# A change to a kernel

A Trainium2 kernel in raw Bass for eight cores. Each change is traced through the code before it is run; then its result is given, and at the end why.

## The inputs

From the reference program:

~~~python
kernel_name = 'mk_adaln_d1_jaxref_1024_b7b79e'
def setup_inputs(seed: int = 0):
    np.random.seed(seed)
    _w = jnp.asarray
    def _L0_attn_setup():
        import jax, jax.numpy as jnp
        import numpy as np
        HID = 1024
        HEADS = 16
        HEAD_DIM = HID // HEADS
        key = jax.random.key(seed)
        ks = jax.random.split(key, 6)
        N, S = (4, 4096)
        scale = 1.0 / np.sqrt(HID)
        return {'x': jax.random.normal(ks[0], (N, S, HID), dtype=jnp.float32), 'Wq': jax.random.normal(ks[1], (HID, HID), dtype=jnp.float32) * scale, 'Wk': jax.random.normal(ks[2], (HID, HID), dtype=jnp.float32) * scale, 'Wv': jax.random.normal(ks[3], (HID, HID), dtype=jnp.float32) * scale, 'Wo': jax.random.normal(ks[4], (HID, HID), dtype=jnp.float32) * scale, 'bo': jnp.zeros((HID,), dtype=jnp.float32)}
    _L0_attn_in = _L0_attn_setup()
    def _L0_ffn_setup():
        import jax, jax.numpy as jnp
        import numpy as np
        B, S, D, E, K = (4, 2048, 1024, 8, 2)
        EPS, W_THRES, TEMP = (0.0001, 0.1, 1.0)
        key = jax.random.key(seed)
        k1, k2, k3, k4, k5 = jax.random.split(key, 5)
        x = jax.random.normal(k1, (B, S, D), dtype=jnp.float32)
        gate_W = jax.random.normal(k2, (D, E), dtype=jnp.float32) * 0.02
        gate_b = jnp.zeros((E,), dtype=jnp.float32)
        expert_W = jax.random.normal(k3, (E, D, D), dtype=jnp.float32) * 0.02
        expert_b = jnp.zeros((E, D), dtype=jnp.float32)
        return {'x': x, 'gate_W': gate_W, 'gate_b': gate_b, 'expert_W': expert_W, 'expert_b': expert_b}
    _L0_ffn_in = _L0_ffn_setup()
    _L0_c = _w((lambda *s: np.random.randn(*s).astype(np.float32) * 0.05)(16, 1024))
    _L0_wmod = _w((lambda *s: np.random.randn(*s).astype(np.float32) * 0.05)(1024, 6 * 1024) * (1024 ** -0.5))
    _d = {
        "L0_attn_x": _L0_attn_in["x"],
        "L0_attn_Wq": _L0_attn_in["Wq"],
        "L0_attn_Wk": _L0_attn_in["Wk"],
        "L0_attn_Wv": _L0_attn_in["Wv"],
        "L0_attn_Wo": _L0_attn_in["Wo"],
        "L0_attn_bo": _L0_attn_in["bo"],
        "L0_ffn_gate_W": _L0_ffn_in["gate_W"],
        "L0_ffn_gate_b": _L0_ffn_in["gate_b"],
        "L0_ffn_expert_W": _L0_ffn_in["expert_W"],
        "L0_ffn_expert_b": _L0_ffn_in["expert_b"],
        "L0_c": _L0_c,
        "L0_wmod": _L0_wmod,
    }
    _x0 = _d["L0_attn_x"]
    _d["L0_attn_x"] = jax.random.normal(jax.random.fold_in(jax.random.key(seed), 1), (16, 2048, 1024), dtype=_x0.dtype)
    del _x0
    return _d
~~~

## The kernel

This version passes the check below. Parts that the changes do not touch are left out, as marked.

~~~python
import numpy as np
import concourse.bass as bass
import concourse.mybir as mybir
from concourse.bass_utils import run_bass_kernel_spmd
F32 = mybir.dt.float32
BF16 = mybir.dt.bfloat16
I32 = mybir.dt.int32
U8 = mybir.dt.uint8
AF = mybir.ActivationFunctionType
ALU = mybir.AluOpType
AX = mybir.AxisListType
HID = 1024
HEADS = 16
HD = 64
NCHUNK = 8
N_SEQ = 2
# ... lines 17 to 20 left out
SEQ = 2048
NT = SEQ // 128
NU = N_SEQ * NT
TRASH = 128
# ... lines 25 to 33 left out
NTH = [sum(1 for m, _ in ORDER[:i + 1] if m == n) for i, (n, _) in enumerate(ORDER)]
# ... lines 35 to 39 left out
MID = 8
RT_D, RT_M, RT_WT, RT_POS, RT_E, RT_OH, RT = 4, 10, 31, 37, 42, 42, 77
NXO = 3
# ... lines 43 to 50 stand in the diff
    return ap[:, 0:512], ap[:, 512:1024]
def build_program():
    nc = bass.Bass("TRN2", target_bir_lowering=False,
                   dynamic_dma_scratch_size=16384)
    def din(name, shape):
        return nc.dram_tensor(name, shape, F32, kind="ExternalInput").ap()
    dx = din("x", [N_SEQ * SEQ, HID])
    dwq = din("wq", [HID, HID])
    dwk = din("wk", [HID, HID])
# ... lines 60 to 67 left out
    dwmod = din("wmod", [HID, 6 * HID])
    did = din("ident", [128, 128])
    dcst = din("cst", [128, C_END])
    dtri = din("tri", [128, 128])
    dout = [nc.dram_tensor(f"out{n}", [TRASH + SEQ, HID], F32, kind="ExternalOutput").ap()
            for n in range(N_SEQ)]
    h2scr = [nc.dram_tensor(f"h2scr{n}", [TRASH + SEQ, HID], BF16).ap() for n in range(N_SEQ)]
    modscr = nc.dram_tensor("modscr", [N_SEQ * 6, HID], BF16).ap()
    def wview(d):
        return d.rearrange("(k p) f -> p k f", p=128)
# ... lines 78 to 80 left out
    def at(name, shape, dtype, off):
        return nc.alloc_sbuf_tensor_at(name, shape, dtype, offset=START + off).ap()
    W16 = 16384
    EXP = at("EXP", [128, NEXP, W16], U8, 0)
    WK = at("WK", [128, NCHUNK, HID], BF16, 0)
    WQ = at("WQ", [128, NCHUNK, HID], BF16, W16)
    WVT = at("WVT", [128, NCHUNK, HID], BF16, 2 * W16)
    WVP = [at("WVP0", [128, NCHUNK, HID], BF16, 3 * W16),
           at("WVP1", [128, NCHUNK, HID], BF16, W16)]
# ... lines 90 to 102 stand in the diff
    ball8 = at("ball8", [NEXP, HID], BF16, SC + 26624)
    ysb = [at("ysb0", [128, HID], F32, SC + 28672)]
    WO_AT = SC + 2 * W16
    WO = at("WO", [128, NCHUNK, HID], BF16, WO_AT)
    WOG = [at("WOG0", [128, NCHUNK, HID], BF16, 2 * W16), WO]
    G = at("G", [128, NCHUNK, HID], BF16, WO_AT)
    RE = WO_AT + W16
    xo = [at(f"xo{i}", [128, HID], F32, RE + 4096 * i) for i in range(NXO)]
    h2b = [at(f"h2b{i}", [128, HID], BF16, RE + 12288 + 2048 * i) for i in range(2)]
# ... lines 112 to 117 stand in the diff
            at("urow1", [33, HID], BF16, RE + 2048)]
    mrow = [at(f"mrow{i}", [N_SEQ, HID], F32, RE + 8192 + 4096 * i) for i in range(2)]
    mrowb = at("mrowb", [N_SEQ, HID], BF16, RE + 16384)
    tsb = [at(f"tsb{i}", [128, 512], BF16, RE + 18432 + 1024 * i) for i in range(2)]
    esb = at("esb", [128, 128], F32, RE + 22528)
    att = at("att", [16, 128], BF16, RE + 23040)
    e16 = at("e16", [16, 64], F32, RE + 23296)
    usum = at("usum", [128, NCHUNK, NT], F32, RE + 23552)
    ccol = at("ccol", [128, NCHUNK, N_SEQ], F32, RE + 24064)
    scol = at("scol", [128, NCHUNK, N_SEQ], F32, RE + 24128)
    ucol = at("ucol", [128, NCHUNK], F32, RE + 24192)
# ... lines 129 to 136 stand in the diff
        size = int(np.prod(shape[1:])) * (2 if dtype == BF16 else 4)
        a = at(name, shape, dtype, top)
        top += -(-size // 32) * 32
# ... lines 140 to 143 left out
    bog = [at("bog0", [1, HID], BF16, RE + 22528), borow]
    cst = place_at("consts", [128, C_END], F32)
# ... lines 146 to 148 left out
    onesb = place_at("onesb", [128, 128], BF16)
# ... lines 150 to 158 left out
    lnst = [place_at(f"lnst{i}", [128, 16], F32) for i in range(3)]
    ffst = lnst[0:2]
    bd8 = place_at("bd8", [128, 128], BF16)
    scw = at("scw", [128, NCHUNK, 65], BF16, top)
# ... lines 163 to 167 left out
    class Routing:
        def __init__(self, n, off):
# ... lines 170 to 174 left out
            self.S, self.P, self.W, self.K, self.R = [
# ... lines 176 to 190 left out
            assert self.off <= off + W16
# ... lines 192 to 194 left out
    RTS = [Routing(0, 7 * W16), Routing(1, WO_AT)]
    psA = nc.alloc_psum_tensor("psA", [128, 1024], F32).ap()
    psB = nc.alloc_psum_tensor("psB", [128, 1024], F32).ap()
    psC = nc.alloc_psum_tensor("psC", [128, 1024], F32).ap()
    psT = nc.alloc_psum_tensor("psT", [128, 1024], BF16).ap()
    psG = nc.alloc_psum_tensor("psG", [128, 512], F32).ap()
    psAB = (psA, psB)
    psR = ((psC[0:33, 512:1024], psG[0:33, :]), (psB[0:33, 0:512], psB[0:33, 512:1024]))
    psH = (psT, psC[:, 512:1024].bitcast(BF16))
    psL = (psG[:, 0:128], psC[:, 0:128])
    psM = (psT.bitcast(F32), psC)
    G_A = [(0, 0, 512, psA[:, 0:512], True), (0, 512, 1024, psA[:, 512:1024], True),
           (1, 128, 640, psB[:, 0:512], True), (1, 640, 1024, psB[:, 512:896], False),
           (7, 896, 1024, psB[:, 896:1024], True), (4, 512, 1024, psC[:, 0:512], True)]
    G_B = [(2, 256, 768, psC[:, 512:1024], True), (2, 768, 1024, psG[:, 0:256], False),
           (6, 768, 1024, psG[:, 256:512], True)]
    G_C = [(3, 384, 896, psA[:, 0:512], True), (3, 896, 1024, psA[:, 512:640], False),
           (5, 640, 1024, psA[:, 640:1024], True)]
    BANK_A = [(psA[:, 0:512], 0), (psA[:, 512:1024], None), (psB[:, 0:512], 0),
              (psB[:, 512:1024], 3), (psC[:, 0:512], 0)]
    BANK_B = [(psC[:, 512:1024], 0), (psG, 2)]
    BANK_C = [(psA[:, 0:512], 0), (psA[:, 512:1024], 1)]
    OUT_A = [(0, 0, 1024, psA), (1, 128, 1024, psB[:, 0:896]),
             (7, 896, 1024, psB[:, 896:1024]), (4, 512, 1024, psC[:, 0:512])]
    OUT_B = [(2, 256, 768, psC[:, 512:1024]), (2, 768, 1024, psG[:, 0:256]),
             (6, 768, 1024, psG[:, 256:512]), (3, 384, 1024, psA[:, 0:640]),
             (5, 640, 1024, psA[:, 640:1024])]
    def sem(name):
        return nc.alloc_semaphore(name)
    d_ct = sem("d_ct")
# ... lines 225 to 241 stand in the diff
    d_h2w = [sem(f"d_h2w{i}") for i in range(2)]
    d_ex = [sem(f"d_ex{e}") for e in range(NEXP)]
    d_bex = sem("d_bex")
    d_gb = [sem(f"d_gb{n}") for n in range(N_SEQ)]
    d_hg = [sem(f"d_hg{i}") for i in range(NHG)]
    d_y = [sem(f"d_y{n}") for n in range(N_SEQ)]
# ... lines 248 to 253 stand in the diff
    t_gb = sem("t_gb")
    t_gt = sem("t_gt")
    t_t = sem("t_t")
# ... lines 257 to 268 left out
    v_one = sem("v_one")
# ... lines 270 to 272 left out
    v_gm = sem("v_gm")
    v_rs = sem("v_rs")
    v_ln = sem("v_ln")
# ... lines 276 to 281 stand in the diff
    v_mid = sem("v_mid")
    v_fd = sem("v_fd")
    v_ga = sem("v_ga")
# ... lines 285 to 290 left out
    s_hr = sem("s_hr")
    s_r = sem("s_r")
    s_T = sem("s_T")
    s_g = sem("s_g")
# ... lines 295 to 299 left out
    s_h2 = sem("s_h2")
    s_T2 = sem("s_T2")
    s_gx = sem("s_gx")
# ... lines 303 to 330 stand in the diff
                    m = t.matmul(psR[n][h], scw[:, k, 32:65], halves(WK[:, k, :])[h],
                                 start=(k == 0), stop=(k == NCHUNK - 1))
# ... lines 333 to 339 stand in the diff
                    m = t.matmul(psR[n][h], scw[:, k, 0:33], halves(WQ[:, k, :])[h],
                                 start=(k == 0), stop=(k == NCHUNK - 1))
            m.then_inc(t_r, 1)
        def mod_row(j):
            W, done = {3: (WM3, d_wmj), 2: (WM4[0], d_wm4[0]), 4: (WM4[1], d_wm4[1]),
                       5: (WM0, d_wm5)}[j]
            t.wait_ge(done, 16)
            ps = halves(psC[0:N_SEQ, :])
            if j == 3:
                t.wait_ge(s_g, 2 * GE)
            elif j == 2:
                t.wait_ge(s_t, 4 * NCHUNK)
            elif j == 4:
                t.wait_ge(v_row, 2)
            else:
                t.wait_ge(v_fd, 16)
            if j in (3, 4):
                for c in range(NCHUNK):
                    for k in range(NCHUNK):
                        m = t.matmul(psC[:, 2 * c:2 * c + 2], W[:, k, 128 * c:128 * c + 128],
                                     csil[:, k, :], start=(k == 0), stop=(k == NCHUNK - 1))
                m.then_inc(t_row, 1)
                return
            for k in range(NCHUNK):
                for h in range(2):
                    m = t.matmul(ps[h], csil[:, k, :], W[:, k, 512 * h:512 * h + 512],
                                 start=(k == 0), stop=(k == NCHUNK - 1))
            m.then_inc(t_row, 1)
        def gate_shift():
            t.wait_ge(d_cst2, 4 * 16)
            t.wait_ge(v_row, 2)
            for n in range(N_SEQ):
                for k in range(NCHUNK):
                    m = t.matmul(psC[:, 512 + 8 * n:520 + 8 * n],
# ... lines 374 to 376 left out
        def turn(i):
            n, u = divmod(i, NT)
            t.wait_ge(s_hr, i + 1)
# ... lines 380 to 383 left out
            else:
                t.wait_ge(s_T, i)
            for k in range(NCHUNK):
                m = t.transpose(psT[:, 128 * k:128 * k + 128],
                                HR[:, u, 128 * k:128 * k + 128], id128[:])
            m.then_inc(t_T, 1)
        def gram(u, banks, blocks):
            if u == 0:
                for ps, pos in banks:
                    a = 512 if pos is None else 384 - 128 * pos
                    t.matmul(ps, id128[:], nid[:, a:a + 512], start=True, stop=False)
            for r, a, b, ps, last in blocks:
                m = t.matmul(ps, HR[:, u, 128 * r:128 * r + 128], HR[:, u, a:b],
                             start=False, stop=(u == NT - 1 and last))
            return m
        def gram_first(i):
            n, u = divmod(i, NT)
            t.wait_ge(s_hr, i + 1)
            if i == 0:
                t.wait_ge(v_nid, 3)
            elif u == 0:
                t.wait_ge(s_g, GE)
            m = gram(u, BANK_A, G_A)
            if u == NT - 1:
                m.then_inc(t_ga, 1)
# ... lines 409 to 415 stand in the diff
                gram(u, BANK_B, G_B)
            if c == 0:
                t.wait_ge(s_g, GE * n + 1)
            for u in us:
                gram(u, BANK_C, G_C).then_inc(t_gb, 1)
        def gram_turn(n, g):
            i = NCHUNK - 2 - g
            if g == 0:
                t.wait_ge(s_g, GE * (n + 1))
            if n == 0:
                t.wait_ge(s_T, NT + g + 1)
# ... lines 427 to 434 left out
        def gk(n, w):
            i, h = NCHUNK - 1 - w // 2, w % 2
            x = 2 * NCHUNK * n + w
            ps = halves(psC)[1] if n == 0 else halves(psC)[w % 2]
            if w == 0:
                t.wait_ge(s_g, GE * (n + 1))
                t.wait_ge(v_a, NCHUNK * (n + 1))
                t.wait_ge(s_r, 6 * (n + 1))
                if n:
                    t.wait_ge(v_row, 1)
            elif n == 0:
                t.wait_ge(s_t, w)
            elif w >= 2:
                t.wait_ge(s_t, x - 1)
            if i < NCHUNK - 1 and h == 0:
                t.wait_ge(s_gt, (NCHUNK - 1) * n + NCHUNK - 1 - i)
            for j in range(NCHUNK):
                t.matmul(ps, G[:, j, 128 * i:128 * i + 128], halves(AK[n][:, j, :])[h],
                         start=(j == 0), stop=False)
            t.matmul(ps, idS[:], halves(AK[n][:, i, :])[h], start=False, stop=False)
            t.matmul(ps, urow[n][0:1, 128 * i:128 * i + 128], halves(prow[n][0:1, :])[h],
                     start=False, stop=True).then_inc(t_t, 1)
        def energy(n, w):
            i, h = NCHUNK - 1 - w // 2, w % 2
            t.wait_ge(s_t, 2 * NCHUNK * n + w + 1)
            for b in range(4):
                c = 512 * h + 128 * b
                m = t.matmul(psG[:, 0:128], WQ[:, i, c:c + 128],
                             tsb[w % 2][:, 128 * b:128 * b + 128],
                             start=(w == 0 and b == 0), stop=False)
            m.then_inc(t_e, 1)
        def energy_rows(n):
            for b in range(NCHUNK):
                m = t.matmul(psG[:, 0:128], urow[n][32:33, 128 * b:128 * b + 128],
# ... lines 469 to 471 left out
        def mid_sel(n):
            if n == 0:
                t.wait_ge(s_T, NU)
# ... lines 475 to 485 left out
        def fold(n, k):
            ps = (psB, psC)[n]
            if k == 0:
                t.wait_ge(v_mid, MID * (n + 1))
                if n == 0:
                    t.wait_ge(d_wvt, 16)
                    t.wait_ge(s_g, GE + 3)
# ... lines 493 to 498 left out
        def values(n, v):
            c, h = VALUES[n][v]
            ps = psAB[v % 2] if n == 0 else psC
# ... lines 502 to 504 left out
            if n == 0:
                if v < 2:
                    t.wait_ge(s_g, 2 * GE)
# ... lines 508 to 519 left out
        def output(i):
            n, a = divmod(i, NT)
            ps = psAB[i % 2]
# ... lines 523 to 547 left out
        def gate(i):
            n, u = divmod(i, NT)
            t.wait_ge(s_T2, i + 1)
            if u == 0:
# ... lines 552 to 554 left out
                else:
                    t.wait_ge(s_v, NU)
# ... lines 557 to 560 left out
        def ranks(n):
            t.wait_ge(v_rt, RT * n + RT_M)
            rM2 = RTS[n].M.rearrange("p u e -> p (u e)")
            t.matmul(psG[:, 128:256], trib[:], rM2, start=True, stop=True)
            t.matmul(psG[:, 256:384], onesb[:], rM2, start=True,
                     stop=True).then_inc(t_wt, 1)
        def table(n, c):
            t.wait_ge(v_rt, RT * n + RT_OH + 4 * (c + 1))
            r = RTS[n]
            for i in range(4):
                m = t.matmul(psG[:, 384:384 + 2 * NJ], r.oh[c % 2][:, i, :],
# ... lines 572 to 589 left out
        def turn3(i):
            if i >= 2:
                t.wait_ge(s_ht, i - 1)
            elif i == 0:
                t.wait_ge(s_T2, NU)
# ... lines 595 to 599 left out
        def expert(i, pieces):
# ... lines 601 to 608 left out
            if i < 2:
                t.wait_ge(v_x1, X1 * NU)
# ... lines 611 to 613 left out
            for w in range(16):
                k, h = divmod(w, 2)
                t.matmul(halves(y)[h], hgT[i % 3][:, k, :], pieces[w][0],
# ... lines 617 to 619 left out
            for h in range(2):
                m = t.matmul(halves(y)[h], eone[n][0:NEXP, j:j + 1].to_broadcast([NEXP, 128]),
                             halves(ball8)[h], start=False, stop=True)
# ... lines 623 to 657 stand in the diff
            elif c == 2:
                q_row(1)
        mid_att(0)
        mod_row(3)
        for w in range(NT):
            if w % 2 == 0 and w // 2 < NCHUNK - 1:
                gram_turn(1, w // 2)
            gk(1, w)
            if w:
                energy(1, w - 1)
            if w % 2:
                fold(0, w // 2)
        energy(1, NT - 1)
        energy_rows(1)
        mod_row(2)
        mod_row(4)
        gate_shift()
        for v in range(NT):
# ... lines 676 to 682 left out
            if v == 13:
                mod_row(5)
        for a in range(NU + 3):
            if a == 20:
                ranks(0)
            if a < NU:
# ... lines 689 to 691 left out
            if 2 <= a < NU + 2:
# ... lines 693 to 712 left out
    def dve(v):
        def cc(a, n):
            return cst[:, a:a + n]
        def bc(ap, k, shape):
            return ap.unsqueeze(k).to_broadcast(shape)
        def by_channel():
            for j, (to, ps) in enumerate(((scol, psG), (ccol, psC[:, 512:1024]))):
# ... lines 720 to 752 stand in the diff
                v.tensor_scalar(AK[n][:, k, :], WK[:, k, :], ccol[:, k, n:n + 1], None,
                                ALU.mult).then_inc(v_a, 1)
# ... lines 755 to 761 stand in the diff
        def mod_row(j):
            ps = psC[0:N_SEQ, :]
            v.wait_ge(t_row, (3, 2, 4, 5).index(j) + 1)
            if j == 5:
                v.wait_ge(d_modw, 16)
            cols = psC[:, 0:16].rearrange("p (k n) -> p k n", n=N_SEQ)
            if j == 3:
                v.tensor_copy(shift, cols).then_inc(v_col, 1)
                v.tensor_copy(shiftb, cols).then_inc(v_row, 1)
            elif j == 4:
# ... lines 772 to 778 stand in the diff
                v.scalar_tensor_tensor(mrow[0], mrow[1], 2.0, ps,
                                       ALU.mult, ALU.mult).then_inc(v_rs, 1)
                v.wait_ge(v_rs, b + 2)
                v.tensor_scalar_max(mrow[0], mrow[0], 0.25).then_inc(v_rs, 1)
                v.wait_ge(v_rs, b + 3)
                v.scalar_tensor_tensor(mrowb, mrow[1], 2.0, mrow[0],
                                       ALU.mult, ALU.mult).then_inc(v_row, 1)
        def gates():
            v.wait_ge(d_cst2, 4 * 16)
            v.wait_ge(v_row, 3)
            for n in range(N_SEQ):
                v.tensor_tensor(gatem[n], gatew,
                                scale[:, :, n:n + 1].to_broadcast([128, NCHUNK, NEXP]),
                                ALU.mult).then_inc(v_gm, 1)
            v.wait_ge(t_gm, 1)
            for n in range(N_SEQ):
                v.tensor_tensor(gbm[n], psC[:, 512 + 8 * n:520 + 8 * n], gbrep,
# ... lines 796 to 803 stand in the diff
                v.bn_stats(c[:, 6 * h:6 * h + 6], halves(x)[h]).then_inc(v_ln, 1)
            v.wait_ge(v_ln, b + 2)
# ... lines 806 to 808 left out
        def ln_factors(i):
            c = lnst[i % 3]
# ... lines 811 to 813 left out
            v.tensor_scalar(c[:, 13:14], c[:, 12:13], c[:, 15:16], -1.0,
                            ALU.mult, ALU.mult).then_inc(v_f, 1)
        def energies(n):
            b = MID * n
            v.wait_ge(t_e, NE * (n + 1))
            if n == 0:
                v.wait_ge(d_cst, 16)
            else:
                v.wait_ge(t_sel, 1)
            v.tensor_tensor(esb, psG[:, 0:128], cc(C_DIAG, 128), ALU.mult).then_inc(v_mid, 1)
# ... lines 824 to 836 left out
            v.tensor_scalar(att.rearrange("p (l b) -> p l b", l=8),
                            bc(e16[:, 32:48], 1, [16, 8, 16]), e16[:, 18:19], None,
                            ALU.mult).then_inc(v_mid, 1)
        def block_diagonal(n):
# ... lines 841 to 843 left out
            v.tensor_tensor(bd8, psM[n][:, 0:128], cc(C_DIAG, 128), ALU.mult).then_inc(v_mid, 1)
        def folded(n, k):
# ... lines 846 to 848 left out
            v.tensor_copy(WVP[n][:, k, :].rearrange("p (a d) -> p a d", a=HEADS),
                          (psB, psC)[n].rearrange("p (d a) -> p a d", a=HEADS)).then_inc(v_fd, 1)
        def gate_weights(n):
# ... lines 852 to 859 left out
            for m8 in range(NCHUNK):
                v.tensor_tensor(WOG[n][:, m8, :], WO[:, m8, :], garep[n],
                                ALU.mult).then_inc(v_ga, 1)
            v.tensor_tensor(bog[n], borow, garep[n][0:1, :], ALU.mult).then_inc(v_ga, 1)
        def out_tile(i):
# ... lines 865 to 875 left out
            for h in range(2):
                v.bn_stats(c[:, 6 * h:6 * h + 6], halves(x)[h]).then_inc(v_x1, 1)
# ... lines 878 to 881 left out
        def out_factors(i):
# ... lines 883 to 886 left out
            v.tensor_scalar(c[:, 13:14], c[:, 12:13], c[:, 15:16], -1.0,
                            ALU.mult, ALU.mult).then_inc(v_nm, 1)
        U8 = [128, NT, NEXP]
        U88 = [128, NT, NEXP, NEXP]
        def choose(n):
# ... lines 892 to 895 left out
            if n == 0:
                v.wait_ge(d_cst2, 4 * 16)
                v.wait_ge(t_v, NU)
            else:
                v.wait_ge(t_o, NU)
                v.wait_ge(v_rt, b)
            v.tensor_tensor(r.S, psL[n].rearrange("p (u e) -> p u e", u=NT),
                            bc(gbm[n], 1, U8), ALU.add).then_inc(v_rt, 1)
# ... lines 904 to 912 left out
            v.tensor_tensor(r.B[1].rearrange("p (u g) -> p u g", u=NT),
                            r.B[1].rearrange("p (u g) -> p u g", u=NT),
                            bc(cc(C_TRI, 64), 1, [128, NT, 64]), ALU.mult).then_inc(v_rt, 1)
# ... lines 916 to 921 left out
        def weigh(n):
# ... lines 923 to 930 left out
            v.tensor_tensor(r.P, r.P, bc(r.n, 2, U8), ALU.mult).then_inc(v_rt, 1)
# ... lines 932 to 934 left out
            v.tensor_tensor(r.P, r.P, r.M, ALU.mult).then_inc(v_rt, 1)
# ... lines 936 to 940 left out
            v.scalar_tensor_tensor(r.W, r.P, 0.5, bc(r.n, 2, U8),
                                   ALU.mult, ALU.mult).then_inc(v_rt, 1)
# ... lines 943 to 946 left out
            v.tensor_tensor(r.Q2, r.Q, bc(r.W, 1, [128, 2, NT, NEXP]),
                            ALU.mult).then_inc(v_rt, 1)
# ... lines 949 to 951 left out
        def place(n):
# ... lines 953 to 957 left out
            v.tensor_copy(r.T, psG[:, 256:384].rearrange("p (u e) -> p e u", u=NT)).then_inc(v_rt, 1)
            v.wait_ge(v_rt, b + 23)
            v.tensor_tensor_scan(r.I.rearrange("p e u -> p (e u)"), cc(C_RST, 128),
                                 r.T.rearrange("p e u -> p (e u)"), 0.0,
                                 ALU.mult, ALU.add).then_inc(v_rt, 1)
# ... lines 963 to 970 left out
            v.tensor_tensor_scan(cum, cc(C_ONE, NEXP), cnt, 0.0, ALU.mult, ALU.add).then_inc(v_rt, 1)
# ... lines 972 to 974 left out
            v.scalar_tensor_tensor(r.I, bc(bas, 2, EM), 128.0, r.T,
                                   ALU.mult, ALU.add).then_inc(v_rt, 1)
            v.wait_ge(v_rt, b + 30)
            v.tensor_tensor(r.R, psG[:, 128:256].rearrange("p (u e) -> p u e", u=NT),
                            r.I.rearrange("p e u -> p u e"), ALU.add).then_inc(v_rt, 1)
            v.wait_ge(v_rt, b + 31)
            v.tensor_tensor(r.Q2, r.Q, bc(r.R, 1, [128, 2, NT, NEXP]),
                            ALU.mult).then_inc(v_rt, 1)
# ... lines 983 to 986 left out
            v.tensor_scalar(r.pos, r.slot, 1.0 / 128, -63.5 / 128, ALU.mult,
                            ALU.add).then_inc(v_rt, 1)
# ... lines 989 to 991 left out
            v.tensor_scalar(r.j, r.pos, -2.0 ** 23, 128.0, ALU.add,
                            ALU.mult).then_inc(v_rt, 1)
# ... lines 994 to 1001 left out
            v.tensor_scalar_min(r.E, r.E, float(NEXP - 1)).then_inc(v_rt, 1)
            v.wait_ge(v_rt, b + 40)
            v.tensor_scalar(eone[n], r.E, cc(C_P, 1), None, ALU.is_equal).then_inc(v_rt, 1)
            v.tensor_scalar(eoff[n], r.E, 0.0, None, ALU.add).then_inc(v_rt, 1)
        def onehot(n, c):
# ... lines 1007 to 1009 left out
            k, u = divmod(4 * c, NT)
            s = slice(4 * c, 4 * c + 4)
# ... lines 1012 to 1019 left out
            v.tensor_tensor(rhs[:, :, 0, :], oj, bc(cc(C_TOK + u, 4), 2, AJ),
                            ALU.mult).then_inc(v_rt, 1)
            v.tensor_tensor(rhs[:, :, 1, :], oj, bc(r.wk[:, s], 2, AJ),
                            ALU.mult).then_inc(v_rt, 1)
# ... lines 1024 to 1026 left out
        def finish(n):
            b = RT * n
            r = RTS[n]
            tab = psG[:, 384:384 + 2 * NJ]
# ... lines 1031 to 1033 left out
            v.scalar_tensor_tensor(idx[n], r.E, cc(C_P, 1), tab[:, 0:NJ],
                                   ALU.mult, ALU.add).then_inc(v_rt, 1)
            v.tensor_copy(wsl[n], tab[:, NJ:2 * NJ]).then_inc(v_rt, 1)
        def combine(i):
# ... lines 1038 to 1044 left out
            elif 1 <= i <= NXO:
                v.wait_ge(d_x1w[i - 1], 16 * XO.count(i - 1))
            elif i == 4:
                for k in range(2):
                    v.wait_ge(d_h2w[k], 16 * NT)
            elif i == 5:
                v.wait_ge(t_g, NU)
# ... lines 1052 to 1058 stand in the diff
        v.wait_ge(d_id, 16)
        v.tensor_scalar(idS, id128, float(SEQ), None, ALU.mult).then_inc(v_nid, 1)
        v.wait_ge(v_nid, 1)
        v.tensor_scalar(nid[:, 384:512], id128, -float(SEQ), None, ALU.mult).then_inc(v_nid, 1)
        for i in range(NU):
# ... lines 1064 to 1080 stand in the diff
        mod_row(3)
        for k in range(8):
            folded(0, k)
            modulate(0, k // 4, 2 * (k % 4))
            modulate(0, k // 4, 2 * (k % 4) + 1)
        mod_row(2)
        mod_row(4)
# ... lines 1088 to 1094 left out
        mod_row(5)
        for n in range(N_SEQ):
            gate_weights(n)
        for i in range(NU):
# ... lines 1099 to 1110 left out
        out_factors(NU - 1)
# ... lines 1112 to 1121 left out
                finish(1)
    def act(s):
        def normed1(i):
# ... lines 1125 to 1135 stand in the diff
                     (urow[n], slice(32, 33)))[j]
            s.wait_ge(t_r, 3 * n + j + 1)
            for h in range(2):
                s.activation(halves(to)[h][p, :], psR[n][h][p, :], AF.Copy).then_inc(s_r, 1)
        def ln_std(i):
            c = lnst[i % 3]
            s.wait_ge(v_ln, LN * i + 4)
            s.activation(c[:, 14:15], c[:, 13:14], AF.Sqrt).then_inc(s_ln, 1)
# ... lines 1144 to 1149 stand in the diff
            for r, a, b, ps in outs:
                s.activation(G[:, r, a:b], ps, AF.Copy).then_inc(s_g, 1)
        def gram_first_out(n):
# ... lines 1153 to 1165 left out
        def gk(n, w):
            x = 2 * NCHUNK * n + w
            i = NCHUNK - 1 - w // 2
            s.wait_ge(t_t, x + 1)
            if w >= 2:
                s.wait_ge(t_e, NE * n + w - 1)
            elif n:
                s.wait_ge(t_e, NE)
            s.activation(tsb[w % 2], halves(psC)[1] if n == 0 else halves(psC)[w % 2],
                         AF.Copy, scale=ccol[:, i, n:n + 1]).then_inc(s_t, 1)
# ... lines 1176 to 1178 left out
        def values(n, v):
            c, h = VALUES[n][v]
            ps = psAB[v % 2] if n == 0 else psC
# ... lines 1182 to 1184 left out
            for po in range(2):
                src = ps[64 * po:64 * po + 64, :].rearrange("p (sg m j) -> p j m sg", m=8, j=2)
                for jl in range(2):
                    m = s.activation(SCR[64 * jl:64 * jl + 64, 2 * c + po, :,
                                         64 * h:64 * h + 64], src[:, jl, :, :], AF.Copy)
# ... lines 1190 to 1194 left out
        def normed(i):
# ... lines 1196 to 1200 left out
            s.activation(h2b[i % 2], xo[XO[i]], AF.Identity, bias=c[:, 13:14],
# ... lines 1202 to 1217 left out
        for i in range(NU):
            if i != NT - 1:
                if i + 2 < NU:
                    ln_std(i + 2)
                if i + 1 < NU:
                    normed1(i + 1)
            if i == NT:
# ... lines 1225 to 1230 stand in the diff
            w = i - NT
# ... lines 1232 to 1241 stand in the diff
        rows_out(1, 1)
        rows_out(1, 2)
        gram_rest_out(1)
        for w in range(NT):
            if w % 2 == 0 and w // 2 < NCHUNK - 1:
                gram_turned(1, w // 2)
            gk(1, w)
# ... lines 1249 to 1252 left out
        for a in range(NU + 2):
# ... lines 1254 to 1257 left out
            if a < NU:
                x1_std(a)
            if 1 <= a < NU + 1:
# ... lines 1261 to 1264 left out
        for i in range(NI):
# ... lines 1266 to 1271 left out
            for k in range(NCHUNK):
                m = s.activation(hgT[i % 3][:, k, :], psH[i % 2][:, 128 * k:128 * k + 128],
                                 AF.Identity, bias=shift[:, k, n:n + 1], scale=scale[:, k, n:n + 1])
            m.then_inc(s_ht, 1)
    def pool(g):
        def load_expert(e):
            g.dma_start(EXP[:, e, :].bitcast(BF16).rearrange("p (k f) -> p k f", k=NCHUNK),
                        wview(dexp[e])).then_inc(d_ex[e], 16)
# ... lines 1280 to 1292 left out
        def scatter(i):
            n, j = ORDER[i]
            g.wait_ge(v_y, i + 1)
            if j == 0:
                for k in range(NXO):
                    g.wait_ge(d_x1w[k], 16 * sum(b == k for b in XO[:NT * (n + 1)]))
            if NTH[i] > 1:
                g.wait_ge(d_y[n], 16 * (NTH[i] - 1))
            g.indirect_dma_start(dout[n], bass.IndirectOffsetOnAxis(idx[n][:, j:j + 1], 0),
                                 ysb[i % NYS], None, compute_op=ALU.add).then_inc(d_y[n], 16)
# ... lines 1303 to 1312 stand in the diff
        g.dma_start(gbrep, dgbr).then_inc(d_cst2, 16)
        g.wait_ge(t_md, 2)
        mod_row(3, WM3, d_wmj)
        g.wait_ge(s_hr, NU)
        g.wait_ge(t_e, NE)
        g.dma_start(WVT, wview(dwvt)).then_inc(d_wvt, 16)
        g.wait_ge(t_gb, 2 * NT)
        mod_row(2, WM4[0], d_wm4[0])
        mod_row(4, WM4[1], d_wm4[1])
        g.wait_ge(t_t, 4 * NCHUNK)
        g.dma_start(WO, wview(dwo)).then_inc(d_wo, 16)
        mod_row(5, WM0, d_wm5)
# ... lines 1325 to 1331 left out
        g.wait_ge(t_v, NU)
# ... lines 1333 to 1344 left out
                gather(i + AHEAD)
            scatter(i)
        for n in range(N_SEQ):
# ... lines 1348 to 1356 stand in the diff
            b = XO[i]
            if i >= NXO:
# ... lines 1359 to 1362 left out
            y.dma_start(xo[b], dx[128 * i:128 * i + 128, :]).then_inc(d_xo[b], 16)
# ... lines 1364 to 1367 left out
        def x1_store(i):
            n, u = divmod(i, NT)
            r = TRASH + 128 * u
            y.wait_ge(v_x1, X1 * i + 1)
            y.dma_start(dout[n][r:r + 128, :], xo[XO[i]]).then_inc(d_x1w[XO[i]], 16)
        def h2_store(i):
            n, u = divmod(i, NT)
            r = TRASH + 128 * u
            y.wait_ge(s_h2, i + 1)
            y.dma_start(h2scr[n][r:r + 128, :], h2b[i % 2]).then_inc(d_h2w[i % 2], 16)
# ... lines 1378 to 1390 stand in the diff
        row_out(2)
        for i in range(2):
            out_load(i)
# ... lines 1394 to 1398 left out
        for i in range(NU):
            x1_store(i)
            if i and i + 2 < NU:
# ... lines 1402 to 1404 left out
        h2_store(NU - 1)
        y.wait_ge(t_o, NT + 13)
        y.wait_ge(d_modw, 32)
        for n in range(N_SEQ):
            y.dma_start(gb2[n], row(n, 5).to_broadcast([128, HID])).then_inc(d_gb[n], 16)
        for k in range(NXO):
# ... lines 1411 to 1417 stand in the diff
        block.tensor(pe)
        block.vector(dve)
        block.scalar(act)
# ... lines 1421 to 1423 left out
def _constants():
# ... lines 1425 to 1431 left out
    c[:, C_TOK:C_RST] = TRASH + 128 * np.arange(NT) + np.arange(128)[:, None]
# ... lines 1433 to 1438 left out
def _stage_shared(Wq, Wk, Wv, Wo, bo, gate_W, gate_b, expert_W, expert_b, wmod):
    f32 = np.float32
    wq_p = np.ascontiguousarray(
        Wq.reshape(HID, HEADS, HD).transpose(0, 2, 1).reshape(HID, HID), dtype=f32)
    wk_p = np.ascontiguousarray(
        Wk.reshape(HID, HEADS, HD).transpose(0, 2, 1).reshape(HID, HID), dtype=f32)
    wvt_p = np.ascontiguousarray(
        Wv.T.reshape(HEADS, 8, 8, HID).transpose(1, 2, 0, 3).reshape(HID, HID), dtype=f32)
    return {
# ... lines 1448 to 1453 left out
        "cst": _constants(),
# ... lines 1455 to 1460 left out
def kernel(L0_attn_x, L0_attn_Wq, L0_attn_Wk, L0_attn_Wv, L0_attn_Wo,
# ... lines 1462 to 1475 left out
    for c in range(n_cores):
        m = dict(shared)
        m["x"] = np.ascontiguousarray(x[N_SEQ * c:N_SEQ * (c + 1)], dtype=np.float32).reshape(
            N_SEQ * SEQ, HID)
# ... lines 1480 to 1485 left out
~~~

## The check

Each version is built for the chip and then run in the instruction-level simulator with its race detector on. The run must end, and the outputs must be finite and agree with the reference within bounds. A version can fail by a data race, a semaphore race, a deadlock, NaN or inf, wrong values, a read of memory that it has not written, or a refusal by the build. The simulator fills memory that was never written with NaN and refuses most reads of bytes that still belong to an earlier tile.

## Change 1, to the kernel above

~~~diff
--- before.py
+++ after.py
@@ -43,8 +43,12 @@
 XO = [i % NXO for i in range(NU)]
 XON = [i // NXO + 1 for i in range(NU)]
 VALUES = [[(v % 8, v // 8) for v in range(NT)], [divmod(v, 2) for v in range(NT)]]
-ROWS_AT = (5, 6, 7)
-G_K = 8
+ROWS_AT = (2, 3)
+GK_AT = (0,) * 4 + (1,) * 8 + (2,) * 4
+XB = [i % 7 for i in range(NT)] + [i % 3 for i in range(NT)]
+XBP = [max([j for j in range(i) if XB[j] == XB[i]], default=-1) for i in range(NU)]
+XBN = [XB[:i + 1].count(XB[i]) for i in range(NU)]
+NCK = 4 * NCHUNK
 NE = NT + 1
 GA, GE = 4, 9
 def halves(ap):
@@ -90,13 +94,14 @@
     H1T = [[at(f"H1T{n}{h}", [128, NCHUNK, SEQ // 2], BF16, (4 + 2 * n + h) * W16)
             for h in range(2)] for n in range(N_SEQ)]
     WM3 = at("WM3", [128, NCHUNK, HID], BF16, 3 * W16)
-    WM7 = at("WM7", [128, NCHUNK, HID], BF16, 7 * W16)
     WM0 = at("WM0", [128, NCHUNK, HID], BF16, 0)
     SC = NEXP * W16
     SCR = at("SCR", [128, HEADS, 8, 128], BF16, SC)
     HR = at("HR", [128, NT, HID], BF16, SC)
     WM4 = [at(f"WM4{i}", [128, NCHUNK, HID], BF16, SC + W16 * i) for i in range(2)]
-    xb = [at(f"xb{i}", [128, HID], F32, 2 * W16 + 4096 * i) for i in range(3)]
+    xb = ([at(f"xb{i}", [128, HID], F32, 2 * W16 + 4096 * i) for i in range(3)]
+          + [at(f"xb{i + 3}", [128, HID], F32, 7 * W16 + 4096 * i) for i in range(4)])
+    ck = [at(f"ck{i}", [128, HID], F32, 6 * W16 + 4096 * i) for i in range(4)]
     hg = [at(f"hg{i}", [128, HID], BF16, SC + 2048 * i) for i in range(NHG)]
     hgT = [at(f"hgT{i}", [128, NCHUNK, 128], BF16, SC + 16384 + 2048 * i) for i in range(3)]
     gb2 = [at(f"gb2{n}", [128, HID], BF16, SC + 22528 + 2048 * n) for n in range(N_SEQ)]
@@ -112,6 +117,7 @@
     h2T = at("h2T", [128, NCHUNK, 128], BF16, RE + 16384)
     ysb += [at(f"ysb{i}", [128, HID], F32, RE + 4096 * (i - 1)) for i in range(1, NYS)]
     A0 = at("A0", [128, NCHUNK, HID], BF16, RE)
+    WM1 = at("WM1", [128, NCHUNK, HID], BF16, RE)
     AK = [A0, WK]
     prow = [at("prow0", [33, HID], BF16, 2 * W16 + 12288), at("prow1", [33, HID], BF16, RE)]
     urow = [at("urow0", [33, HID], BF16, 2 * W16 + 14336),
@@ -129,8 +135,8 @@
     wcol = at("wcol", [128, NCHUNK], F32, RE + 24224)
     ucolb = at("ucolb", [128, NCHUNK], BF16, RE + 24256)
     nid = at("nid", [128, HID], BF16, RE + 20480)
-    zero = at("zero", [128, HID], F32, SC + 16384)
-    zerob = at("zerob", [128, HID], BF16, SC + 20480)
+    zero = at("zero", [128, HID // 2], F32, RE + 16384)
+    zerob = at("zerob", [128, HID], BF16, RE + 16384)
     top = RE + 18432
     def place_at(name, shape, dtype):
         nonlocal top
@@ -225,17 +231,15 @@
     d_id = sem("d_id")
     d_cst = sem("d_cst")
     d_cst2 = sem("d_cst2")
-    d_wm = [sem(f"d_wm{j}") for j in range(2)]
+    d_ck = [sem(f"d_ck{i}") for i in range(4)]
     d_wm5 = sem("d_wm5")
     d_wmj = sem("d_wmj")
     d_modw = sem("d_modw")
-    d_wk = sem("d_wk")
-    d_wq = sem("d_wq")
     d_wm4 = [sem(f"d_wm4{i}") for i in range(2)]
     d_wo = sem("d_wo")
     d_wvt = sem("d_wvt")
     d_z = sem("d_z")
-    d_xb = [sem(f"d_xb{i}") for i in range(3)]
+    d_xb = [sem(f"d_xb{i}") for i in range(7)]
     d_xo = [sem(f"d_xo{i}") for i in range(NXO)]
     d_rep = [sem(f"d_rep{n}") for n in range(N_SEQ)]
     d_x1w = [sem(f"d_x1w{i}") for i in range(NXO)]
@@ -248,6 +252,7 @@
     t_md = sem("t_md")
     t_row = sem("t_row")
     t_r = sem("t_r")
+    t_uc = sem("t_uc")
     t_gm = sem("t_gm")
     t_T = sem("t_T")
     t_ga = sem("t_ga")
@@ -276,6 +281,7 @@
     v_f = sem("v_f")
     v_u = sem("v_u")
     v_cs = sem("v_cs")
+    v_ck = sem("v_ck")
     v_sm = sem("v_sm")
     v_a = sem("v_a")
     v_hm = sem("v_hm")
@@ -303,28 +309,35 @@
     s_ht = sem("s_ht")
     def pe(t):
         def mod_first(j):
-            W, ps = ((WM3, psG), (WM7, psC[:, 512:1024]))[j]
-            t.wait_ge(d_wm[j], 16)
+            W, ps = ((WM3, psG), (WM1, psC[:, 512:1024]))[j]
+            t.wait_ge(v_ck, NCHUNK * (2 - j))
             for c in range(NCHUNK):
                 for k in range(NCHUNK):
                     m = t.matmul(ps[:, 2 * c:2 * c + 2], W[:, k, 128 * c:128 * c + 128],
                                  csil[:, k, :], start=(k == 0), stop=(k == NCHUNK - 1))
             m.then_inc(t_md, 1)
-        def u_row(n):
-            ps = psR[n]
-            if n == 0:
-                t.wait_ge(v_cs, 2)
-            else:
-                t.wait_ge(s_g, GE + 3)
-            t.wait_ge(v_sm, 5 * n + 2)
+        def u_sum(u):
+            for h in range(2):
+                m = t.matmul(psR[0][h][0:1, :], onesb[:, 0:1], halves(HR[:, u, :])[h],
+                             start=(u == 0), stop=(u == NT - 1))
+            if u == NT - 1:
+                m.then_inc(t_r, 1)
+        def u_col():
             for k in range(NCHUNK):
-                m = t.matmul(ps[k // 4][0:1, 128 * (k % 4):128 * (k % 4) + 128],
+                m = t.matmul(psC[:, 640 + k:641 + k], urow[0][0:1, 128 * k:128 * k + 128],
+                             onesb[0:1, 0:1], start=True, stop=True)
+            m.then_inc(t_uc, 1)
+        def u_row():
+            t.wait_ge(s_g, GE + 3)
+            t.wait_ge(v_sm, 5)
+            for k in range(NCHUNK):
+                m = t.matmul(psR[1][k // 4][0:1, 128 * (k % 4):128 * (k % 4) + 128],
                              ucolb[:, k:k + 1], id128[:], start=True, stop=True)
             m.then_inc(t_r, 1)
         def k_rows(n):
-            t.wait_ge(v_sm, 5 * n + 5)
+            t.wait_ge(v_sm, 5 * n + 3)
             if n == 0:
-                t.wait_ge(d_wk, 16)
+                t.wait_ge(v_ck, 3 * NCHUNK)
             t.wait_ge(s_r, 6 * n + 2)
             for k in range(NCHUNK):
                 for h in range(2):
@@ -333,7 +346,7 @@
             m.then_inc(t_r, 1)
         def q_row(n):
             if n == 0:
-                t.wait_ge(d_wq, 16)
+                t.wait_ge(v_ck, NCK)
             t.wait_ge(s_r, 6 * n + 4)
             for k in range(NCHUNK):
                 for h in range(2):
@@ -409,7 +422,9 @@
         def gram_rest(n, c):
             us = range(4 * c, 4 * c + 4)
             if c == 0:
-                if n:
+                if n == 0:
+                    t.wait_ge(s_r, 2)
+                else:
                     t.wait_ge(s_t, 2 * NCHUNK)
                     t.wait_ge(v_mid, 1)
             for u in us:
@@ -623,35 +638,40 @@
             m.then_inc(t_y, 1)
             return ev, nxt
         t.wait_ge(s_sil, 1)
+        t.wait_ge(v_one, 1)
         for i in range(NT):
             turn(i)
             gram_first(i)
+            u_sum(i)
         for c in range(4):
             gram_rest(0, c)
         t.wait_ge(s_g, GE)
         mod_first(1)
         mod_first(0)
+        u_col()
+        a = 0
         for w in range(NT):
             turn(NT + w)
             if w < NCHUNK - 1:
                 gram_turn(0, w)
             if w in ROWS_AT:
-                (u_row, k_rows, q_row)[ROWS_AT.index(w)](0)
-            a = 2 * (w - G_K)
-            if a >= 0:
+                (k_rows, q_row)[ROWS_AT.index(w)](0)
+            if GK_AT[w] >= 1:
                 gk(0, a)
-            if a >= 1:
+                if a:
+                    energy(0, a - 1)
+                a += 1
+            gram_first(NT + w)
+            if GK_AT[w] >= 2:
+                gk(0, a)
                 energy(0, a - 1)
-            gram_first(NT + w)
-            if a >= 0:
-                gk(0, a + 1)
-                energy(0, a)
+                a += 1
         energy(0, NT - 1)
         energy_rows(0)
         for c in range(4):
             gram_rest(1, c)
             if c == 0:
-                u_row(1)
+                u_row()
             elif c == 1:
                 mid_sel(0)
                 k_rows(1)
@@ -720,33 +740,39 @@
                 v.wait_ge(t_md, 2)
                 v.tensor_scalar_add(to, ps[:, 0:16].rearrange("p (k n) -> p k n", n=N_SEQ),
                                     float(j)).then_inc(v_cs, 1)
-        def tile_sums(i):
-            n, u = divmod(i, NT)
-            v.wait_ge(s_T, i + 1)
-            if n and u == 0:
-                v.wait_ge(v_sm, 1)
+        def tile_sums(u):
+            v.wait_ge(s_T, NT + u + 1)
             v.reduce_sum(usum[:, :, u:u + 1],
-                         H1T[n][u // 8][:, :, 128 * (u % 8):128 * (u % 8) + 128],
+                         H1T[1][u // 8][:, :, 128 * (u % 8):128 * (u % 8) + 128],
                          axis=AX.X).then_inc(v_u, 1)
-        def sums(n):
-            b = 5 * n
-            v.wait_ge(v_u, NT * (n + 1))
+        def sums_first():
             v.wait_ge(v_cs, 2)
-            if n == 0:
-                v.wait_ge(v_one, 4)
-            else:
-                v.wait_ge(t_r, 3)
+            v.wait_ge(v_one, 3)
+            v.tensor_copy(scw[:, :, 32], scol[:, :, 0]).then_inc(v_sm, 1)
+            v.wait_ge(t_uc, 1)
+            v.tensor_tensor(wcol, psC[:, 640:648], ccol[:, :, 0], ALU.mult).then_inc(v_sm, 1)
+            v.wait_ge(v_sm, 2)
+            v.scalar_tensor_tensor(scw[:, :, 64], scol[:, :, 0], float(SEQ), wcol,
+                                   ALU.mult, ALU.add).then_inc(v_sm, 1)
+        def sums_second():
+            v.wait_ge(v_u, NT)
             v.reduce_sum(ucol, usum, axis=AX.X).then_inc(v_sm, 1)
-            v.wait_ge(v_sm, b + 1)
+            v.wait_ge(v_sm, 4)
             v.tensor_copy(ucolb, ucol).then_inc(v_sm, 1)
-            v.tensor_tensor(wcol, ucol, ccol[:, :, n], ALU.mult).then_inc(v_sm, 1)
-            v.tensor_copy(scw[:, :, 32], scol[:, :, n]).then_inc(v_sm, 1)
-            v.wait_ge(v_sm, b + 3)
-            v.scalar_tensor_tensor(scw[:, :, 64], scol[:, :, n], float(SEQ), wcol,
+            v.tensor_tensor(wcol, ucol, ccol[:, :, 1], ALU.mult).then_inc(v_sm, 1)
+            v.wait_ge(t_r, 3)
+            v.tensor_copy(scw[:, :, 32], scol[:, :, 1]).then_inc(v_sm, 1)
+            v.wait_ge(v_sm, 6)
+            v.scalar_tensor_tensor(scw[:, :, 64], scol[:, :, 1], float(SEQ), wcol,
                                    ALU.mult, ALU.add).then_inc(v_sm, 1)
+        def cast(c):
+            j, k = divmod(c, NCHUNK)
+            v.wait_ge(d_ck[c % 4], 16 * (c // 4 + 1))
+            v.tensor_copy((WM1, WM3, WK, WQ)[j][:, k, :], ck[c % 4]).then_inc(v_ck, 1)
         def key_weights(n):
             if n == 0:
-                v.wait_ge(d_wk, 16)
+                v.wait_ge(v_ck, 3 * NCHUNK)
+                v.wait_ge(v_cs, 2)
             else:
                 v.wait_ge(t_r, 5)
             for k in range(NCHUNK):
@@ -755,7 +781,8 @@
         def modulate(n, h, k):
             if h == 0 and k == 0:
                 v.wait_ge(s_T, NT * (n + 1))
-                v.wait_ge(v_u, NT * (n + 1))
+                if n:
+                    v.wait_ge(v_u, NT)
             a = H1T[n][h][:, k, :]
             v.tensor_scalar(a, a, ccol[:, k, n:n + 1], scol[:, k, n:n + 1],
                             ALU.mult, ALU.add).then_inc(v_hm, 1)
@@ -772,7 +799,9 @@
                 v.tensor_scalar_add(scale, cols, 1.0).then_inc(v_row, 1)
             else:
                 b = 0 if j == 2 else 3
-                if j == 5:
+                if j == 2:
+                    v.wait_ge(d_z, 96)
+                else:
                     v.wait_ge(v_row, 2)
                 v.tensor_scalar(mrow[1], ps, 0.0, 0.5, ALU.is_ge, ALU.subtract).then_inc(v_rs, 1)
                 v.wait_ge(v_rs, b + 1)
@@ -796,8 +825,8 @@
                                 ALU.add).then_inc(v_gm, 1)
         def ln_stats(i):
             b = LN * i
-            x, c = xb[i % 3], lnst[i % 3]
-            v.wait_ge(d_xb[i % 3], 16 * (i // 3 + 1))
+            x, c = xb[XB[i]], lnst[i % 3]
+            v.wait_ge(d_xb[XB[i]], 16 * XBN[i])
             if i >= 3:
                 v.wait_ge(s_hr, i - 2)
             for h in range(2):
@@ -1052,7 +1081,6 @@
             v.scalar_tensor_tensor(ysb[i % NYS], psAB[i % 2], wsl[n][:, j:j + 1],
                                    gb2[n], ALU.mult, ALU.mult).then_inc(v_y, 1)
         v.memset(onesb, 1.0).then_inc(v_one, 1)
-        v.memset(zero, 0.0).then_inc(v_one, 1)
         v.memset(zerob, 0.0).then_inc(v_one, 1)
         v.memset(scw, 0.0).then_inc(v_one, 1)
         v.memset(nid, 0.0).then_inc(v_nid, 1)
@@ -1064,17 +1092,20 @@
             ln_stats(i)
             if i:
                 ln_factors(i - 1)
-            if i >= 3:
-                tile_sums(i - 3)
+            if i < NT:
+                cast(2 * i)
+                cast(2 * i + 1)
+            if i >= NT + 3:
+                tile_sums(i - NT - 3)
             if i == NT + 2:
                 by_channel()
-                sums(0)
-            if i == NT + 7:
+                sums_first()
+            if i == NT + 3:
                 key_weights(0)
         ln_factors(NU - 1)
-        for i in range(NU - 3, NU):
-            tile_sums(i)
-        sums(1)
+        for u in range(NT - 3, NT):
+            tile_sums(u)
+        sums_second()
         energies(0)
         block_diagonal(0)
         key_weights(1)
@@ -1125,11 +1156,9 @@
             n, u = divmod(i, NT)
             c = lnst[i % 3]
             s.wait_ge(v_f, 2 * (i + 1))
-            if i == 8:
-                s.wait_ge(d_z, 64)
             if n:
                 s.wait_ge(t_gb, u + 1)
-            s.activation(HR[:, u, :], xb[i % 3], AF.Identity, bias=c[:, 13:14],
+            s.activation(HR[:, u, :], xb[XB[i]], AF.Identity, bias=c[:, 13:14],
                          scale=c[:, 15:16]).then_inc(s_hr, 1)
         def rows_out(n, j):
             to, p = ((urow[n], slice(0, 1)), (prow[n], slice(0, 33)),
@@ -1144,6 +1173,8 @@
         def turned(i):
             n, u = divmod(i, NT)
             s.wait_ge(t_T, i + 1)
+            if i == NT:
+                s.wait_ge(v_ck, NCK)
             s.activation(H1T[n][u // 8][:, :, 128 * (u % 8):128 * (u % 8) + 128],
                          psT.rearrange("p (k t) -> p k t", k=NCHUNK), AF.Copy).then_inc(s_T, 1)
         def gram_out(outs):
@@ -1225,6 +1256,7 @@
                 gram_rest_out(0)
             turned(i)
             if i == NT - 1:
+                rows_out(0, 0)
                 gram_first_out(0)
                 ln_std(i + 2)
                 normed1(i + 1)
@@ -1232,10 +1264,10 @@
             if 0 <= w < NCHUNK - 1:
                 gram_turned(0, w)
             if w in ROWS_AT:
-                rows_out(0, ROWS_AT.index(w))
-            if w >= G_K:
-                gk(0, 2 * (w - G_K))
-                gk(0, 2 * (w - G_K) + 1)
+                rows_out(0, 1 + ROWS_AT.index(w))
+            if w >= 0:
+                for a in range(sum(GK_AT[:w]), sum(GK_AT[:w + 1])):
+                    gk(0, a)
         gram_first_out(1)
         rows_out(1, 0)
         exps(0)
@@ -1303,10 +1335,6 @@
         def mod_row(j, W, done):
             g.dma_start(W, wview(dwmod[:, HID * j:HID * (j + 1)])).then_inc(done, 16)
         g.dma_start(id128, did).then_inc(d_id, 16)
-        mod_row(1, WM7, d_wm[1])
-        mod_row(0, WM3, d_wm[0])
-        g.dma_start(WK, wview(dwk)).then_inc(d_wk, 16)
-        g.dma_start(WQ, wview(dwq)).then_inc(d_wq, 16)
         g.dma_start(trib, dtri).then_inc(d_cst2, 16)
         g.dma_start(gatew, wview(dgw)).then_inc(d_cst2, 16)
         g.dma_start(borow, dbo).then_inc(d_cst2, 16)
@@ -1348,9 +1376,16 @@
             g.wait_ge(d_y[n], 16 * NJ)
     def sp(y):
         def ln_load(i):
-            if i >= 3:
-                y.wait_ge(s_hr, i - 2)
-            y.dma_start(xb[i % 3], dx[128 * i:128 * i + 128, :]).then_inc(d_xb[i % 3], 16)
+            if XBP[i] >= 0:
+                y.wait_ge(s_hr, XBP[i] + 1)
+            y.dma_start(xb[XB[i]], dx[128 * i:128 * i + 128, :]).then_inc(d_xb[XB[i]], 16)
+        def chunk(c):
+            j, k = divmod(c, NCHUNK)
+            if c >= 4:
+                y.wait_ge(v_ck, c - 3)
+            rows = slice(128 * k, 128 * k + 128)
+            src = (dwmod[rows, HID:2 * HID], dwmod[rows, 0:HID], dwk[rows, :], dwq[rows, :])[j]
+            y.dma_start(ck[c % 4], src).then_inc(d_ck[c % 4], 16)
         def reps(n):
             y.dma_start(garep[n], row(n, 2).to_broadcast([128, HID])).then_inc(d_rep[n], 16)
         def out_load(i):
@@ -1378,13 +1413,19 @@
         y.dma_start(ctsb, dct.rearrange("(k p) n -> p k n", p=128)).then_inc(d_ct, 16)
         for i in range(3):
             ln_load(i)
-        y.dma_start(cst, dcst).then_inc(d_cst, 16)
+        for c in range(4):
+            chunk(c)
         for i in range(3, NU):
             ln_load(i)
-            if i == 4:
-                y.wait_ge(v_one, 3)
+            for c in (2 * i - 2, 2 * i - 1):
+                if c < NCK:
+                    chunk(c)
+            if i == NT + 1:
+                y.dma_start(cst, dcst).then_inc(d_cst, 16)
+                y.wait_ge(v_one, 2)
                 for n in range(N_SEQ):
-                    y.dma_start(dout[n][0:TRASH, :], zero).then_inc(d_z, 16)
+                    for h in range(2):
+                        y.dma_start(halves(dout[n][0:TRASH, :])[h], zero).then_inc(d_z, 16)
                     y.dma_start(h2scr[n][0:TRASH, :], zerob).then_inc(d_z, 16)
         y.wait_ge(t_e, 2 * NE)
         y.wait_ge(t_gb, 2 * NT)
@@ -1411,7 +1452,7 @@
             y.wait_ge(d_x1w[k], 16 * XO.count(k))
         for k in range(2):
             y.wait_ge(d_h2w[k], 16 * NT)
-        y.wait_ge(d_z, 64)
+        y.wait_ge(d_z, 96)
         for n in range(N_SEQ):
             y.wait_ge(d_y[n], 16 * NJ)
     with nc.Block() as block:
~~~

### Trace

**1. Hunks, in order.**
- `ROWS_AT`, `GK_AT`: new schedule for the row and `gk` work. `XB`, `XBP`, `XBN`: seven x slots for the first sequence, three for the second. `NCK` = 32.
- `WM7` goes. `xb3`–`xb6` lie at 7·W16 (`H1T11`), `ck0`–`ck3` at 6·W16 (`H1T10`), `WM1` at RE.
- `zero` and `zerob` share RE+16384.
- Semaphores: `d_ck`, `t_uc`, `v_ck` come; `d_wm`, `d_wk`, `d_wq` go; `d_xb` has seven.
- PE: `u_sum` and `u_col` for sequence 0, `u_row` for sequence 1 only; waits move to `v_ck`.
- DVE: `cast`, `sums_first`, `sums_second`; `zero` memset gone; `d_z` wait before `mrowb`.
- ACT: the `d_z` wait goes, `turned(16)` waits `v_ck` 32, `rows_out(0, 0)` moves to i=15, `gk` follows `GK_AT`.
- Pool loses four weight loads; SP gains `chunk`, a later `cst` load and six zero stores.

**2. Do the x slots lose data?** `ln_load(7)` takes slot 0, `XBP`=0, and waits `s_hr` 1. `ln_load(16)` takes slot 0, previous use 14, and waits 15. `ln_load(17)` waits 16; `ln_load(18)` takes slot 2, previous use 9, and waits 10; `ln_load(31)` follows 28. `XBN[16]`=4 (0, 7, 14, 16), one transfer in flight per semaphore. The normalising activation itself waits `v_f`, so the statistics have also read the slot.

**3. Do the new slots clash with `H1T`?** Slots 3 to 6 are last read by tile 13. `H1T11` is first written at `turned(24)`, which needs PE's turn 24 and so `s_hr` 25. `ck` lies in `H1T10`, and `turned(16)` waits `s.wait_ge(v_ck, NCK)`. Both are ordered.

**4. Can the chunk stream deadlock?** SP trip 3 issues x3 and chunks 4 and 5, which wait `v_ck` 1 and 2; DVE trip 0 supplies both casts. A middle trip, SP 9: chunks 16, 17 wait 13, 14, casts 12, 13 of DVE trip 6, whose x6 is already issued. Last: chunks 30 and 31 follow `ln_load(16)`, which waits `s_hr` 15. DVE trip 15 runs `ln_factors(14)` before `cast(30)`, and `normed1(14)` is on ACT at trip 13, so the wait is met. `ln_load(17)` waits `s_hr` 16, fed by `ln_factors(15)` at DVE trip 16 after `cast(31)`. No cycle.

**5. Are the cast targets free and named right?** Casts 0–7 fill `WM1`, 8–15 `WM3`, 16–23 `WK`, 24–31 `WQ`. `mod_first(1)` waits 8, `mod_first(0)` 16, `k_rows(0)` 24, `q_row(0)` 32. `A0` overlays `WM1`; `key_weights(0)` waits `v_cs` 2, which follows `t_md` 2, so PE has read `WM1`. The reload of `WM3` waits `t_md` 2.

**6. Zero stores.** `zero` is 512·4 = 2048 bytes, exactly the bytes that the bf16 `zerob` memset clears, so it reads as written zeros. `v_one` counts onesb, zerob, scw; SP waits 2, DVE 3. Six stores make 96. `mrowb` shares those bytes and its first writer, j=2, waits `d_z` 96.

**7. Does `u_sum` collide with the Gram banks?** `psR[0]` is psC's second bank and psG. `G_A` uses psA, psB and psC's first bank only. `start` is at u=0 and `stop` at 15, in banks of their own. `rows_out(0, 0)` waits `t_r` 1, and `gram_rest(0, 0)` waits `s_r` 2 before opening `BANK_B`. `HR[0]` is overwritten after `t_gb` 1, later in PE order than all sums.

**8. Is `u_col` ordered with its neighbours?** PE runs `mod_first(1)`, writing `psC[:, 512:528]`; `mod_first(0)`, writing psG; then `u_col()`, eight matmuls into `psC[:, 640 + k:641 + k]`. Operands: `urow[0]` is complete by `s_r` 2, and K=1, M=128, N=1 is legal. Every later accumulation in the bank starts afresh, so written-bits are harmless.

DVE at i=18 runs `by_channel`, which waits `t_md` 2, reads psG, then reads `psC[:, 512:1024]` columns 0 to 15. The question is whether PE can be writing columns 640–647 then. The increment that makes `t_md` 2 is on the matmul immediately before `u_col`. `u_col` has no wait at all; in particular none on `v_cs`, which counts the finish of `by_channel`. The removed `u_row(0)` had `t.wait_ge(v_cs, 2)` before its write to this bank, and that protection left with it.

The bytes differ, but columns 512–1023 are one 2 KiB bank and both accesses cover all four quadrants. The Trainium skill's page "PSUM — Partial Sum Buffer" states that a TensorE write and a VectorE read of one bank and quadrant at once collide, disjoint columns included, and that guarding must be by bank and quadrant. Nothing orders the pair: `sums_first` waits `t_uc` only after `by_channel`.

**9. `v_sm` and the remaining row work.** First set: 1, 2, 3; `k_rows(0)` waits 3, after DVE has read column 640, so that later bank write is ordered. Second set: 4 ucol, 5 ucolb, 6 wcol, 7 and 8 in `scw`; `u_row` waits 5, `k_rows(1)` 8. The `scw` rewrite waits `t_r` 3, after `q_row(0)`.

**10. `gk` order.** `GK_AT` totals 4·0+8+8 = 16. At w=4 PE does gk 0; w=5 gk 1 then energy 0; w=12 gk 8, energy 7, gram, gk 9, energy 8; w=15 gk 14 and 15. ACT takes the same indices. At index 9 ACT waits `t_e` 8, which energy 7 gives before PE's gk 9. Index 2 at w=6 needs `s_gt` 1, and turned blocks start at w=0. No deadlock.

**11. Constants.** `cst` is loaded at SP trip 17; `energies(0)` waits `d_cst`. Whether an unprinted line reads `cst` sooner cannot be seen.

**12. Weighing.** The memory reuse and counts close. One open pair remains: the `u_col` write against the `by_channel` read in psC's second bank, released by the same `t_md` increment. The forecast is a PSUM bank conflict reported as a data race; it depends on the detector judging by bank rather than by byte.

Verdict before the run: it fails with a data race (chance of passing: 30 in 100).

### Result

The version read memory that it had not written, or went out of bounds.

~~~text
RuntimeError: Attempt to read data for sbuf tensor zero_120 (id: 83) accessed memory that's potentially conflicting with
  - zerob_121 (line 86, 
~~~

## Trying a fix

The message refuses a read of `zero_120` (id 83) because its bytes are potentially in conflict with `zerob_121`; "line 86" follows the latter name, and the text is cut there. Both tensors start at RE+16384. `zero` has 512 * 4 = 2048 bytes per partition, `zerob` 1024 * 2 = 2048. The change moved both there and removed `v.memset(zero, 0.0)`, so only `zerob` is written. SP waits `v_one` 2 and stores `zero`, an allocation never written, whose bytes belong to the other. The values are zero, but step 6 counts bytes and not the tensor that owns them. A repair must read these bytes through `zerob` with a float32 view. A second memset of `zero` would instead take them from the `zerob` stores. No other printed pair is read this way.

~~~diff
--- before.py
+++ after.py
@@ -136,6 +136,6 @@
     ucolb = at("ucolb", [128, NCHUNK], BF16, RE + 24256)
     nid = at("nid", [128, HID], BF16, RE + 20480)
-    zero = at("zero", [128, HID // 2], F32, RE + 16384)
     zerob = at("zerob", [128, HID], BF16, RE + 16384)
+    zero = zerob.bitcast(F32)
     top = RE + 18432
     def place_at(name, shape, dtype):
~~~

`zero` becomes a [128, 512] float32 view of the written tensor, so all six stores read `zerob`; `v_one` 2 and `d_z` 96 remain right, and no bytes are added. The view follows the form of `psT.bitcast(F32)`. The open risk is the pair of step 8: `u_col` may write psC's second bank while `by_channel` reads it, and a detector that judges by bank would now report that race. Left-out early readers of `cst` are a smaller risk. Chance of passing: 55 in 100.

The patched version failed with a data race.

~~~text
PsumBankConflict: PSUM bank conflict (core 0): DVE READ(psC) and the earlier PE WRITE(psC) both use PSUM bank 5, partitions 0-31, and nothing orders them: the earlier instruction is PE instruction #497 and engine DVE is only synchronized with PE instructions through #489. Two engines may not access one 2048-byte PSUM bank within the same 32-partition quadrant at the same time, reads included and whether or not their bytes overlap (here partitions 0-127 on PE and 0-127 on DVE): the bank is one single-ported RAM per partition and the hardware does not arbitrate. On trn2 the NEFF runs to completion and NRT reports TRAINIUM_NC_ERROR_TYPE_PSUM_COLLISION (NRT_EXEC_COMPLETED_WITH_ERR, code 1004), a colliding read can return corrupted data and a colliding Activation or DVE write is mostly dropped; measured for every pairing of a PE write, an Activation read or write and a DVE read or write in one block, clean across quadrants and across banks. Order the two with a semaphore wait, or put them on different banks. (neuron-cc's scheduler fences such pairs, in a pass concourse does not run; Tile 
~~~

### A second try, on top of the first

The first fault is gone; another that it hid now shows, the one step 8 found. The message sets a DVE read of `psC` against the earlier PE write #497, with DVE synchronized only through PE #489. The eight instructions between are the matmuls of `u_col`; #489 is the one whose increment makes `t_md` 2. `by_channel` waits for that count and reads `psC[:, 512:528]`, while `u_col` writes columns 640 to 647 of the same bank, the message's bank 5. The change removed `t.wait_ge(v_cs, 2)` with `u_row(0)`. The repair must hold PE until `by_channel` has read: its second increment of `v_cs` follows the `psC` read. The wait belongs in `u_col`, since a DVE wait on `t_uc` would order only one side. The message is cut after "Tile".

~~~diff
--- before.py
+++ after.py
@@ -324,4 +324,5 @@
                 m.then_inc(t_r, 1)
         def u_col():
+            t.wait_ge(v_cs, 2)
             for k in range(NCHUNK):
                 m = t.matmul(psC[:, 640 + k:641 + k], urow[0][0:1, 128 * k:128 * k + 128],
~~~

The wait orders the `by_channel` reads before `u_col`; `t_uc` orders the next DVE read, and `k_rows(0)` waits `v_sm` 3. The risk is a cycle: `by_channel` stands at DVE trip 18, whose `ln_stats` needs `s_hr` 16 and whose `ln_factors(17)` needs `ln_std(17)` at ACT trip 15. Neither needs PE's turn 16, and `tile_sums` starts at trip 19. What remains is a bank pair or a `cst` reader in left-out lines. Chance of passing: 82 in 100.

The patched version passed the check.

The second run confirms that no race is reported once PE waits; the patched version was not run on a chip. The wait cures the fault but holds PE's turn 16 until `by_channel` has read. "a DVE wait on `t_uc` would order only one side" is false: placed before `by_channel` reads, it orders the pair, and `k_rows(0)`, the next printed PE write there, already waits `v_sm` 3. DVE would wait instead. In the first try, "must read these bytes through `zerob`" is too strong: separate places with a memset each, as before the change, would also satisfy the checker.

## Why change 1 failed

The deciding rule comes from the check's description and the first message: overlapping allocations are allowed, but most reads of bytes that belong to another tensor are refused, a DMA's read of its source here among them. Before the change `zero` and `zerob` had separate places, SC+16384 and SC+20480, and a memset each.

To the zero stores only the checker objects. The memset clears all 2048 bytes and `v_one` 2 follows its increment, so by the code a chip would store zeros (not run).

The second fault has the rule of step 8, from the PSUM page: two engines need an order per bank and quadrant, whatever the bytes. This one a chip could meet.

The trace in hindsight. Step 6 went wrong. It saw the overlay and closed it with "exactly the bytes that the bf16 `zerob` memset clears, so it reads as written zeros". That counts bytes and assumes that the checker follows bytes alone. Asking who writes `zero` under that name gives nobody.

Step 8 holds, though its fault is not what the first message reports. The first try's run, with only the overlay mended, reported that bank conflict, and the patched version, which adds the wait on `v_cs`, passed. So step 12's forecast named a real fault, and the detector does judge by bank, but it was not the failure that the version met first. Its "The memory reuse and counts close" repeats the error of step 6.

Step 12 also ranked the bank pair without asking what the run meets earlier: the zero store needs `s_hr` 16, while `t.wait_ge(s_g, GE)` before `mod_first(1)` waits for all nine Gram outputs of the first sequence, so the store likely comes first.

The other counts recheck: 32 chunks, six stores making 96, sixteen `gk`.

To carry over. When a change places two raw Bass tensors on the same bytes, check for each tensor that the last write to those bytes before each of its reads was made through that tensor or a view of it; equal bytes do not satisfy this checker.
